# Two routed expert passes around multi-head attention over sixteen sequences

A Trainium2 kernel in raw Bass, and a series of changes to it. Each change is traced through the code, then its result is given.

The kernel routes 32 token tiles to eight experts, runs attention over sixteen sequences, routes the tokens again in three lots, and runs the experts a second time over 39 padded tiles per pass. In the first pass gpsimd gathers rows into `Xs`, PE, ACT and DVE compute one expert tile at a time, and sync stores each result from a ring of output slots to `mid`, from where gpsimd's `fetch` brings it back into `X`. After gpsimd's loop over the attention groups, `place` writes each token's row from `XX` to its slot in `slots`, sync's `fetch_tile` loads expert tiles into the 15-slot ring `Xs2`, and `scatter` sends the second-pass outputs to `out`. All engines run their own instruction streams, and only hand-written semaphores order them. `y_ready` counts finished outputs over both passes, while `y_kept`, `y_out`, `lot_out` and `x2_in` count completed DMAs.

## The inputs

The reference program's inputs, by name, type and shape:

~~~text
L0_attn_x: float32 [16, 256, 128]
L0_attn_wq: float32 [128, 128]
L0_attn_wk: float32 [128, 128]
L0_attn_wv: float32 [128, 128]
L0_attn_wproj: float32 [128, 128]
L0_attn_g_rms: float32 [8]
L0_ffn_Wr: float32 [8, 128]
L0_ffn_br: float32 [8]
L0_ffn_W1: float32 [8, 512, 128]
L0_ffn_b1: float32 [8, 512]
L0_ffn_W2: float32 [8, 128, 512]
L0_ffn_b2: float32 [8, 128]
~~~

## The kernel

This version passes the check below. Parts that the changes do not touch are left out, as marked.

~~~python
import concourse.bass as bass
from concourse import mybir
from contextlib import ExitStack
import numpy as np
P = 128
SEQ_TILES = 2
N_SEQ = 16
N_TILES = N_SEQ * SEQ_TILES
T = SEQ_TILES * P
N_HEAD = 16
HD = P // N_HEAD
N_EXP = 8
D_FF = 512
FC = D_FF // P
EPS = 1e-5
S_TILES = N_TILES + N_EXP - 1
N_PAIR = N_TILES // 2
CH = 4
N_CHUNK = N_TILES // CH
GH = 4
N_GRP = N_HEAD // GH
R_XS = 7
R_WS = 3
R_YS = 6
R_Y2 = 8
LEAD = 5
SPLIT = 3 * HD
R_QK = 8
R_V = 5
MAX_LEAD = 6
QKT_LEAD = 7
FIRST = -20
N_LOT = 1 + N_CHUNK
ROW = P + 3
ROW_STEP = P + 16
CAP = N_TILES * P + P
R_X2 = 15
ROUTE_LOTS = ((0, 18), (18, 26), (26, 32))
POOL_NORM_AT = 41
POOL_LOGITS_AT = 44
NORM_AT = {56: 1}
INVERSE_AT = {43: 0, 57: 1}
LOGITS_AT = {57: 1}
HOT_AT = {46: 0, 57: 1}
PICK_AT = {47: 0, 57: 1}
SEEN_AT = {48: 0, 57: 1}
RANK_AT = {51: 0, 59: 1}
PLACE_AT = {51: 0, 59: 1}
PLACE_FROM = {0: 51, 1: 60}
PLACE_TILE = 10
CATCH_UP = 3
TABLE_AT = 60
FULL = ROUTE_LOTS[1][1] - N_EXP + 1
TAIL = 65
DRAIN_AT = 50
LATE_LOADS = 3
DRAIN_FIRST = {1: (65,)}
DRAIN_SECOND = {2: (66, 67), 3: (68,)}
LAST = {"moments": 4, "variance": 5, "inverse": 6, "logits": 6, "hot": 7, "seen": 8, "rank": 10, "place": 9,
        "ends": 10, "gaps": 11, "experts": 12, "offsets": 13}
XN4_LATE = -2
HIGH_AT = {-12: 0, -5: 1}
GATHER_STEP = [-14, -14, -10, -10, -9, -5, -3, -1, -6, -3, -2, 1, 2, 5, 6, 9, 10, 13, 14, 17, 18, 21, 22, 25]
def program(nc, x, wqkvT, wpT, g_rms, wrT, br, w1T, b1, w2T, b2,
            ident, before, ones, expert_rank, tile_start, rope_cos, rope_sin, out):
    F32, F32R, I32, BF16 = mybir.dt.float32, mybir.dt.float32r, mybir.dt.int32, mybir.dt.bfloat16
    ALU, ACT, AX = mybir.AluOpType, mybir.ActivationFunctionType, mybir.AxisListType.X
    ds = bass.ds
    rows = nc.dram_tensor("rows", [N_TILES * P, ROW_STEP], F32).ap()
    slots = nc.dram_tensor("slots", [N_EXP * CAP + P, ROW], F32).ap()
    mid = nc.dram_tensor("mid", [S_TILES * P, P], F32).ap()
# ... lines 72 to 74 left out
    with ctx:
        def sb(name, shape, dt=F32):
            return ctx.enter_context(nc.sbuf_tensor(name, shape, dt))
        def pb(name, shape=(P, 512), dt=F32):
            return ctx.enter_context(nc.psum_tensor(name, list(shape), dt))
        def sem(name):
            return ctx.enter_context(nc.semaphore(name))
        XX = sb("XX", [P, N_TILES, ROW_STEP])
        X, Rstd, NegMr, Id = XX[:, :, 0:P], XX[:, :, P], XX[:, :, P + 1], XX[:, :, P + 2].bitcast(I32)
        XN = sb("XN", [P, 2 * SEQ_TILES, P])
# ... lines 85 to 97 left out
        I = sb("I", [P, P])
# ... lines 99 to 135 left out
        Done = sb("Done", [P, N_EXP + 1])
        Run = sb("Run", [P, len(ROUTE_LOTS), N_EXP])
        Place = sb("Place", [P, N_TILES, N_EXP])
        Mod = sb("Mod", [P, N_TILES], I32)
# ... lines 140 to 152 left out
        Xs = sb("Xs", [P, R_XS, ROW])
        Xs2 = AtCol[:].rearrange("p b d i -> p (b d i)").bitcast(F32)[:, 0:R_X2 * ROW].rearrange("p (u r) -> p u r", r=ROW)
        Xr = sb("Xr", [P, 2, P])
        Pt = sb("Pt", [P, 2, GH, SEQ_TILES, T])
        XT = Pt[:].rearrange("p u h c t -> p (u h c t)").rearrange("p (c x) -> p c x", c=N_CHUNK)
# ... lines 158 to 160 left out
        Bs = sb("Bs", [P, 2, FC])
        HsT = sb("HsT", [P, 2, FC, P])
        Ys = sb("Ys", [P, R_YS, P])
        QkRaw = sb("QkRaw", [P, 2, SEQ_TILES, 2 * P + N_EXP])
        Vg = sb("Vg", [P, R_V, SEQ_TILES, N_GRP, GH * 32 + HD + 1])
        Sq = sb("Sq", [P, 2, 2, SEQ_TILES, P])
        LgT = Sq[:].rearrange("p u q t d -> p u (q t d)")
        Ss = sb("Ss", [P, 2, SEQ_TILES * 2 * N_HEAD])
        Rr = sb("Rr", [P, 2, SEQ_TILES * 2 * N_HEAD])
        Rot = sb("Rot", [P, 2, 2, SEQ_TILES, P])
        RotB = sb("RotB", [P, 2, SEQ_TILES, P])
        Rn = sb("Rn", [P, 2, SEQ_TILES * 2 * N_HEAD, HD])
        Ys2 = Rn[:].rearrange("p u n d -> p (u n d)").rearrange("p (u r) -> p u r", r=P)
        Zero = sb("Zero", [P, HD])
        HL = sb("HL", [P, 2, 2, SEQ_TILES, N_HEAD, 4, HD], F32R)
        QkT = sb("QkT", [P, R_QK, 2, T], F32R)
        Smax = sb("Smax", [P, 2, SEQ_TILES, P])
        NmaxT = sb("NmaxT", [P, 2, T], F32R)
        YuT = sb("YuT", [P, N_GRP, T])
        Rden = sb("Rden", [P, SEQ_TILES * N_HEAD // 2, 2])
        Yn = sb("Yn", [P, SEQ_TILES, P])
        YnT = sb("YnT", [P, T])
        PS = pb("PS", [P, 8, 512])
        x_in = [sem(f"x_in{c}") for c in range(N_CHUNK)]
        turn_in = sem("turn_in")
# ... lines 186 to 210 left out
        xr_ready = sem("xr_ready")
        x2_in = [sem(f"x2_in{u}") for u in range(R_X2)]
        sent_out = sem("sent_out")
        sent_ready = sem("sent_ready")
        lot_out = [sem(f"lot_out{i}") for i in range(len(ROUTE_LOTS))]
        lot_ready = sem("lot_ready")
        lg_terms = sem("lg_terms")
# ... lines 218 to 234 left out
        xs_in = [sem(f"xs_in{u}") for u in range(R_XS)]
        ws_ready = sem("ws_ready")
        xsT_ps = sem("xsT_ps")
        xsT_ready = sem("xsT_ready")
        bs_ready = sem("bs_ready")
        xb_ready = sem("xb_ready")
        h_ps = sem("h_ps")
        hA_ready = sem("hA_ready")
        hB_ready = sem("hB_ready")
        y_ps = sem("y_ps")
        y_ready = sem("y_ready")
        y_kept = [sem(f"y_kept{u}") for u in range(R_YS)]
        y_out = [sem(f"y_out{u}") for u in range(R_Y2)]
        mid_in = [sem(f"mid_in{i}") for i in range(N_LOT + 1)]
        lot_stats = sem("lot_stats")
        lot_terms = sem("lot_terms")
        xn_seq = sem("xn_seq")
        filled6 = sem("filled6")
        emptied6 = sem("emptied6")
        filled7 = sem("filled7")
        emptied7 = sem("emptied7")
        ss_sum = sem("ss_sum")
        ss_ready = sem("ss_ready")
        ln_ready = sem("ln_ready")
        rr_ready = sem("rr_ready")
# ... lines 260 to 267 left out
        score_ps = sem("score_ps")
        exp_ready = sem("exp_ready")
        rden_ready = sem("rden_ready")
        const_done = sem("const_done")
        block = ctx.enter_context(nc.Block())
        N_ALL = N_SEQ * N_GRP
        N_CONST = 16
        END = N_ALL + 5
        LOT = [None, slice(0, 2), slice(2, CH)] + [slice(CH * c, CH * c + CH) for c in range(1, N_CHUNK)]
        LN = [slice(0, N_TILES)] + LOT[1:] + [slice(a, b) for a, b in ROUTE_LOTS]
        STATS_AT = {(-15, -4, 1)[c - 1] if c < 4 else 8 * c - 26: c + 2 for c in range(1, N_CHUNK)}
        ROOT_AT = {(-14, -3, 2)[c - 1] if c < 4 else 8 * c - 23: c + 2 for c in range(1, N_CHUNK)}
        POOL_LOTS = 6
        EARLY = 8
        GATHER_AT = {}
        for j in range(EARLY, N_TILES):
            GATHER_AT.setdefault(GATHER_STEP[j - EARLY], []).append(j)
        FILL = {-18: 40, -16: 1, -14: 4, -13: 0, -12: 3, -10: 4, -9: 3, -8: 3, -7: 4, -6: 3, -5: 2, -4: 2, -3: 1, -2: 2, -1: 1}
        def lot(j):
            return 1 if j < 2 else 2 + j // CH if j >= CH else 2
        TURN_BANKS, LGT_BANKS, LG_BANKS = (0, 1, 4), (2, 3), (6, 5)
        COL_TILES = N_TILES // 2
        HIGH, LOW = ((0, slice(0, 3, 2)), (1, slice(0, 2))), ((0, 1), (1, 2))
        def group(m):
            return 0 <= m < N_ALL
        def seq(n, lead):
            b, r = divmod(n + lead, N_GRP)
            return b if r == 0 and 0 <= b < N_SEQ else -1
        def score_bank(m, pair):
            return 4 if pair else 0 if m % 2 and group(m + MAX_LEAD) else 2
        def max_bank(m, pair):
            return 2 * ((m + pair) % 2)
        use6, use7 = {}, {}
        for n in range(FIRST, END):
            for what, lead in (("yb", -5), ("nmaxT", 2), ("proj", -8)):
                if seq(n, lead) >= 0:
                    use7[what, seq(n, lead)] = len(use7) + 1
            if seq(n, -7) >= 0 or seq(n, 17) >= 0:
                use7["turn", n] = len(use7) + 1
            if group(n - 1) and n % 2 == 0:
                use6["yu", n // 2 - 1] = len(use6) + 1
            for what, lead in (("qkv0", 16), ("qkv1", 14)):
                if seq(n, lead) >= 0:
                    use6[what, seq(n, lead)] = len(use6) + 1
            if group(n + QKT_LEAD):
                use7["qkT", n + QKT_LEAD] = len(use7) + 1
            if n in RANK_AT:
                use6["rank", RANK_AT[n]] = len(use6) + 1
        use7["rank", len(ROUTE_LOTS) - 1] = len(use7) + 1
        rank_sems = {i: (filled6, emptied6, use6["rank", i]) for i in RANK_AT.values()}
        rank_sems[len(ROUTE_LOTS) - 1] = filled7, emptied7, use7["rank", len(ROUTE_LOTS) - 1]
        def rank_bank(i):
            return 6 if i in RANK_AT.values() else 7
        def xt_bank(n):
            return n % 2 if n < S_TILES else 0
        def y_bank(n):
            return 6 + n % 2 if n < S_TILES else 1
        def tile_expert(k, t):
            return (Exp2I if k and t >= FULL else ExpI)[0:1, t:t + 1]
        def count(n, u, ring):
            return len([t for t in range(n + 1) if t % ring == u])
        @block.sync
        def _(sp):
            for dst, src in ((I, ident), (Wr, wrT)):
                sp.dma_start(dst[:], src).then_inc(turn_in, 16)
            for c in range(N_CHUNK):
                a, b = c * CH, (c + 1) * CH
                sp.dma_start(X[:, a:b, :], x_tiles[:, a:b, :]).then_inc(x_in[c], 16)
            for dst, src in ((Ones, ones), (Br, br.partition_broadcast(P)), (Before, before),
                             (Rank, expert_rank), (Start, tile_start.rearrange("a t -> (a t)").partition_broadcast(P))):
                sp.dma_start(dst[:], src).then_inc(route_in, 16)
            sp.dma_start(B1rows[:], b1.rearrange("(r p) -> r p", p=P)).then_inc(b1_in, 16)
            half = N_EXP * D_FF // 2
# ... lines 341 to 359 left out
                sp.dma_start(slots[N_EXP * CAP:N_EXP * CAP + P, :], Sent[:]).then_inc(sent_out, 16)
            for s in range(S_TILES):
                sp.wait_ge(y_ready, s + 1)
                sp.dma_start(mid[s * P:(s + 1) * P, :], Ys[:, s % R_YS, :]).then_inc(y_kept[s % R_YS], 16)
                if s == LATE_LOADS:
                    late_loads()
            for b in range(N_SEQ):
                sp.wait_ge(emptied7, use7["nmaxT", b])
                for g in range(N_GRP):
                    sp.dma_start(QkT[SPLIT:P:32, (N_GRP * b + g) % R_QK, 0, :].bitcast(F32),
                                 NmaxT[g:P:32, b % 2, :].bitcast(F32)).then_inc(max_in[(N_GRP * b + g) % R_QK], 16)
            def fetch_tile(t):
                if t >= R_X2:
                    sp.wait_ge(y_out[(t - R_X2) % R_Y2], 16 * count(t - R_X2, (t - R_X2) % R_Y2, R_Y2))
                first = sp.value_load(OffI[0:1, t:t + 1], min_val=0, max_val=N_EXP * CAP)
                sp.dma_start(Xs2[:, t % R_X2, :], slots[ds(first, P), :]).then_inc(x2_in[t % R_X2], 16)
            sp.wait_ge(offs_ready, 1)
            for i in range(2):
                sp.wait_ge(lot_out[i], 16 * (ROUTE_LOTS[i][1] - ROUTE_LOTS[i][0]))
            for t in range(FULL):
                fetch_tile(t)
            sp.wait_ge(sent_ready, 1)
            for e in range(N_EXP):
                first = sp.value_load(SentI[0:1, e:e + 1], min_val=0, max_val=N_EXP * CAP - P)
                sp.dma_start(slots[ds(first, P), :], Sent[:]).then_inc(sent_out, 16)
            sp.wait_ge(offs_ready, 2)
            sp.wait_ge(sent_out, 16 * (N_EXP + 1))
            sp.wait_ge(lot_out[2], 16 * (ROUTE_LOTS[2][1] - ROUTE_LOTS[2][0]))
            for t in range(FULL, S_TILES):
                fetch_tile(t)
            for u in range(R_Y2):
                sp.wait_ge(y_out[u], 16 * count(S_TILES - 1, u, R_Y2))
        @block.gpsimd
        def _(pool):
            nc.gpsimd.iota(Col[:], [[1, P], [0, 2]], channel_multiplier=0, allow_small_or_imprecise_dtypes=True).then_inc(const_done, 1)
            nc.gpsimd.iota(Tile[:], [[1, S_TILES], [0, 2]], channel_multiplier=0, allow_small_or_imprecise_dtypes=True).then_inc(const_done, 1)
            nc.gpsimd.memset(XX[:, :, ROW:ROW_STEP], 0.0).then_inc(const_done, 1)
            nc.gpsimd.iota(FromEnd[:], [[-1, N_TILES]], base=N_TILES, channel_multiplier=0, allow_small_or_imprecise_dtypes=True).then_inc(const_done, 1)
            nc.gpsimd.iota(Row[:], [[0, 1]], channel_multiplier=1, allow_small_or_imprecise_dtypes=True).then_inc(const_done, 1)
            nc.gpsimd.memset(Xs[:], 0.0).then_inc(const_done, 1)
            nc.gpsimd.memset(Smax[:], 0.0).then_inc(const_done, 1)
            nc.gpsimd.memset(HL[:, :, :, :, :, 3, :].rearrange("p u q t h d -> p (u q t h) d").bitcast(F32), 0.0).then_inc(const_done, 1)
            nc.gpsimd.memset(Vg[:], 0.0).then_inc(const_done, 1)
            nc.gpsimd.iota(Region[:], [[CAP, N_EXP]], channel_multiplier=0, allow_small_or_imprecise_dtypes=True).then_inc(const_done, 1)
# ... lines 404 to 412 left out
            def gather_all():
                def gather(t):
                    u = t % R_XS
                    if t >= R_XS:
                        pool.wait_ge(y_ready, t - R_XS + 1)
                    pool.indirect_dma_start(
                        Xs[:, u, 0:P + 2], None, rows,
                        bass.IndirectOffsetOnAxis(ap=TokI[:, t:t + 1], axis=0),
                        bounds_check=N_TILES * P - 1, oob_is_err=False).then_inc(xs_in[u], 16)
                pool.wait_ge(tok_ready, 1)
                for c in range(N_CHUNK):
                    pool.wait_ge(rows_out[c], 16)
                for t in range(S_TILES):
                    gather(t)
            def place(i, j):
                if j == ROUTE_LOTS[i][0]:
                    pool.wait_ge(lot_ready, i + 1)
                if i in PLACE_FROM:
                    pool.wait_ge(exp_ready, 2 * PLACE_FROM[i] + 1 + j - ROUTE_LOTS[i][0])
                pool.indirect_dma_start(
                    slots, bass.IndirectOffsetOnAxis(ap=SlotI[:, j:j + 1], axis=0),
                    XX[:, j, 0:ROW], None,
                    bounds_check=N_EXP * CAP - 1, oob_is_err=False).then_inc(lot_out[i], 16)
            def scatter(t):
                pool.wait_ge(y_ready, S_TILES + t + 1)
                pool.indirect_dma_start(
                    out, bass.IndirectOffsetOnAxis(ap=Xs2[:, t % R_X2, P + 2:P + 3].bitcast(I32), axis=0),
                    Ys2[:, t % R_Y2, :], None,
                    bounds_check=N_TILES * P - 1, oob_is_err=False).then_inc(y_out[t % R_Y2], 16)
            def fetch(j):
                pool.indirect_dma_start(
                    X[:, j, :], None, mid,
                    bass.IndirectOffsetOnAxis(ap=SlotI[:, j:j + 1], axis=0),
                    bounds_check=S_TILES * P - 1, oob_is_err=False).then_inc(mid_in[lot(j)], 16)
            def lot_layernorm(i):
                r = LN[i]
                pt, ps = nc.gpsimd.tensor_tensor, nc.gpsimd.tensor_scalar
                done = 3 * (i - POOL_LOTS)
                if i <= N_LOT:
                    pool.wait_ge(lot_stats, i)
                else:
                    pool.wait_ge(stats_done, N_CHUNK + r.stop // SEQ_TILES)
                pt(Dm[:, r], St[:, r, 1], St[:, r, 4], ALU.subtract)
                pt(Mean[:, r], St[:, r, 1], St[:, r, 4], ALU.add)
                pt(Var[:, r], St[:, r, 2], St[:, r, 5], ALU.add).then_inc(lot_terms, 1)
                pool.wait_ge(lot_terms, done + 1)
                pt(Dm[:, r], Dm[:, r], Dm[:, r], ALU.mult).then_inc(lot_terms, 1)
                ps(Mean[:, r], Mean[:, r], 0.5, None, ALU.mult)
                ps(Var[:, r], Var[:, r], 1.0 / P, EPS, ALU.mult, ALU.add)
                pool.wait_ge(lot_terms, done + 2)
                ps(Dm[:, r], Dm[:, r], 0.25, None, ALU.mult).then_inc(lot_terms, 1)
                pool.wait_ge(lot_terms, done + 3)
                pt(Var[:, r], Var[:, r], Dm[:, r], ALU.add).then_inc(ln_var, 1)
            gather_all()
            for u in range(R_YS):
                pool.wait_ge(y_kept[u], 16 * count(S_TILES - 1, u, R_YS))
            for j in range(EARLY):
                fetch(j)
            pool.wait_ge(tables_ready, 1)
            def rope(b, tt):
                u = b % 2
                pool.wait_ge(emptied6, use6[f"qkv{tt}", b])
                if b >= 2:
                    pool.wait_ge(rn_ready, b - 1)
                if b >= 1:
                    pool.wait_ge(rot_ready, SEQ_TILES * (b - 1) + tt + 1)
                heads = QkRaw[:, u, tt, 0:2 * P].rearrange("p (q h d) -> p q h d", q=2, d=HD)
                nc.gpsimd.tensor_tensor(Rot[:, u, :, tt, :].rearrange("p q (h d) -> p q h d", d=HD), heads,
# ... lines 481 to 496 left out
            def split(b):
# ... lines 498 to 502 left out
                n = SEQ_TILES * N_HEAD
                if b >= len(HIGH_AT):
                    for qk, slots in HIGH:
                        hl = HL[:, u, qk].rearrange("p t h s d -> p (t h) s d")
                        last = nc.gpsimd.tensor_tensor(hl[:, :, slots, :],
                                                       Rn[:, u, n * qk:n * qk + n].unsqueeze(2).to_broadcast([P, n, 2, HD]),
                                                       Zero[:].unsqueeze(1).unsqueeze(1).to_broadcast([P, n, 2, HD]), ALU.add)
                    last.then_inc(hi_ready, 1)
                pool.wait_ge(hi_ready, b + 1)
                for qk, lo in LOW:
                    hl = HL[:, u, qk].rearrange("p t h s d -> p (t h) s d")
                    last = nc.gpsimd.tensor_tensor(hl[:, :, lo, :], Rn[:, u, n * qk:n * qk + n],
                                                   hl[:, :, 0, :].bitcast(F32), ALU.subtract)
                last.then_inc(hl_ready, 1)
            def lot_logits():
                r = slice(*ROUTE_LOTS[0])
                shape = [P, r.stop - r.start, N_EXP]
                pool.wait_ge(ln_rstd, N_LOT + 2)
# ... lines 521 to 523 left out
                pool.wait_ge(lg_terms, 2)
                nc.gpsimd.tensor_scalar(NegMr[:, r], NegMr[:, r], -1.0, None, ALU.mult).then_inc(ln_shift, 1)
                nc.gpsimd.tensor_tensor(Lg[:, r], Lg[:, r], Br[:].unsqueeze(1).to_broadcast(shape), ALU.add).then_inc(lg_ready, 1)
            for n in range(FIRST, END):
# ... lines 528 to 535 left out
                for j in GATHER_AT.get(n, ()):
                    fetch(j)
                if n == POOL_NORM_AT:
                    lot_layernorm(N_LOT + 1)
                if n == POOL_LOGITS_AT:
                    lot_logits()
                if n == DRAIN_AT:
                    nc.gpsimd.drain()
            for i in range(2):
                for j in range(*ROUTE_LOTS[i]):
                    place(i, j)
            nc.gpsimd.drain()
            first, stop = ROUTE_LOTS[2]
            held = PLACE_TILE + stop - first
            for t in range(PLACE_TILE):
                scatter(t)
            for j in range(first, stop):
                pool.wait_ge(y_ready, S_TILES + PLACE_TILE + j - first)
                place(2, j)
            for t in range(PLACE_TILE, S_TILES):
                now = held + (t - PLACE_TILE) - (t - PLACE_TILE) // CATCH_UP
                pool.wait_ge(y_ready, S_TILES + min(max(now, t + 1), S_TILES))
                scatter(t)
        @block.tensor
        def _(pe):
            def turn_chunk(c):
                pe.wait_ge(x_in[c], 16)
                if c >= len(TURN_BANKS):
                    pe.wait_ge(xnT_ready, c - len(TURN_BANKS) + 1)
                for u in range(CH):
                    last = nc.tensor.transpose(PS[:, TURN_BANKS[c % len(TURN_BANKS)], u * P:(u + 1) * P], X[:, CH * c + u, :], I[:])
                last.then_inc(xnT_ps, 1)
            def logits(r):
                pe.wait_ge(xnT_ready, CH * (r + 1))
                for i in range(CH):
                    last = nc.tensor.matmul(PS[32 * i:32 * i + 32, LGT_BANKS[r], :], Wr32[:], XT[:, CH * r + i, :],
                                            start=True, stop=True)
                last.then_inc(lgT_ps, 1)
            def turn_logits(r):
                pe.wait_ge(lgT_ready, r + 1)
                for u in range(CH):
                    last = nc.tensor.transpose(PS[:, LG_BANKS[r], u * P:(u + 1) * P], LgT[:, r, u * P:(u + 1) * P], I[:])
                last.then_inc(logits_ps, 1)
            def totals():
                pe.wait_ge(totals_ready, 1)
                tot = Seen[:, N_TILES - 1, :]
                nc.tensor.matmul(PS[:, 3, 0:N_EXP], Before[:], tot, start=True, stop=True)
                nc.tensor.matmul(PS[:, 3, N_EXP:2 * N_EXP], Ones[:], tot, start=True, stop=True).then_inc(counts_ps, 1)
            def rank(i):
# ... lines 585 to 588 left out
                if i:
                    nc.tensor.matmul(PS[:, bank, 0:N_EXP], Ones[:], Run[:, i - 1, :], start=True, stop=False)
                last = nc.tensor.matmul(PS[:, bank, 0:N_EXP], Before[:], Seen[:, ROUTE_LOTS[i][1] - 1, :], start=(i == 0), stop=True)
                last = nc.tensor.matmul(PS[:, bank, N_EXP:2 * N_EXP], Ones[:], Run[:, i, :], start=True, stop=True)
                last.then_inc(filled, 1)
# ... lines 594 to 602 left out
            def experts(k):
                K0 = k * S_TILES
                def x_transpose(t):
                    n = K0 + t
                    pe.wait_ge(xr_ready, n + 1)
                    if n >= (1 if k else 2):
                        pe.wait_ge(xsT_ready, n if k else n - 1)
                    nc.tensor.transpose(PS[:, xt_bank(n), 0:P], Xr[:, n % 2, :], I[:]).then_inc(xsT_ps, 1)
                def up(t):
# ... lines 612 to 622 left out
                def down(t):
# ... lines 624 to 627 left out
                    if n >= (1 if k else 2):
                        pe.wait_ge(y_ready, n if k else n - 1)
                    for c in range(FC):
                        last = nc.tensor.matmul(PS[:, y_bank(n), 0:P], HsT[:, n % 2, c, :],
# ... lines 632 to 635 left out
                for t in range(S_TILES + 1):
# ... lines 637 to 650 left out
                    if t >= 1:
                        down(t - 1)
            def fill_const(count):
                for _ in range(count):
                    nc.tensor.matmul(PS[:, 7, :], Col[:, :, 0], Col[:].rearrange("p c i -> p (c i)").unsqueeze(1).to_broadcast([P, 2, 2 * P]),
                                     start=True, stop=True)
# ... lines 657 to 682 left out
            def project_qkv(b, tt):
                if tt == 0:
                    pe.wait_ge(emptied7, use7["turn", N_GRP * b - 17])
                if use6[f"qkv{tt}", b] > 1:
                    pe.wait_ge(emptied6, use6[f"qkv{tt}", b] - 1)
                nc.tensor.matmul(PS[:, 6, 0:3 * P + N_EXP], XnT[:, b % 2, tt * P:(tt + 1) * P], Wqkv[:],
                                 start=True, stop=True).then_inc(filled6, 1)
# ... lines 690 to 703 left out
            def max_scores(m, pair):
# ... lines 705 to 708 left out
                if pair == 1 and group(m - MAX_LEAD):
                    pe.wait_ge(exp_ready, 2 * (m - MAX_LEAD) + 1)
                elif pair == 1 and m:
                    pe.wait_ge(smax_ready, 2 * m - 1)
# ... lines 713 to 719 left out
            def max_transpose(b):
                pe.wait_ge(smax_ready, 2 * N_GRP * (b + 1))
                if not group(N_GRP * b - 2 + MAX_LEAD):
                    pe.wait_ge(emptied7, use7["nmaxT", b] - 1)
                for tt in range(SEQ_TILES):
                    last = nc.tensor.transpose(PS[:, 7, tt * P:(tt + 1) * P], Smax[:, b % 2, tt, :], I[:])
                last.then_inc(filled7, 1)
            def scores(m):
                b, g = divmod(m, N_GRP)
                pe.wait_ge(max_in[m % R_QK], 16 * (m // R_QK + 1))
                pe.wait_ge(smax_ready, min(2 * (m + MAX_LEAD - 1) + 1, 2 * N_ALL))
                if m:
                    pe.wait_ge(exp_ready, 2 * m)
                for c in range(SEQ_TILES):
                    for h in range(GH):
# ... lines 735 to 739 left out
            def values(m):
                b, g = divmod(m, N_GRP)
                if m == N_ALL - 1:
                        pe.wait_ge(exp_ready, 2 * m + 2)
                if m % 2 == 0 and use6["yu", m // 2] > 1:
                    pe.wait_ge(emptied6, use6["yu", m // 2] - 1)
# ... lines 746 to 779 left out
            def fill(n):
                for _ in range(FILL.get(n, 0)):
                    nc.tensor.matmul(PS[:, 5, :], Col[:, :, 0], Col[:].rearrange("p c i -> p (c i)").unsqueeze(1).to_broadcast([P, 2, 2 * P]),
                                     start=True, stop=True)
# ... lines 784 to 827 left out
        def _(act):
            def copy(dst, src):
                return nc.scalar.activation(dst, src, ACT.Copy)
# ... lines 831 to 838 left out
            def chunk_copy(c):
                act.wait_ge(xnT_ps, c + 1)
                copy(XT[:, c, :], PS[:, TURN_BANKS[c % len(TURN_BANKS)], :]).then_inc(xnT_ready, 1)
            def logits_copy(r):
                act.wait_ge(lgT_ps, r + 1)
                copy(LgT[:, r, :], PS[:, LGT_BANKS[r], :]).then_inc(lgT_ready, 1)
            def ids():
                act.wait_ge(at_tile, 1)
                act.wait_ge(const_done, N_CONST)
                nc.scalar.activation(Ids[:, :, 1, :, :], AtTile[:], ACT.Copy, scale=Row[:, 0:1]).then_inc(ids_ready, 1)
            def experts(k):
                K0 = k * S_TILES
                def x_evacuate(t):
                    n = K0 + t
                    act.wait_ge(xsT_ps, n + 1)
                    if n >= 2:
                        act.wait_ge(h_ps, n - 1)
                    copy(XsT[:, n % 2, :], PS[:, xt_bank(n), 0:P]).then_inc(xsT_ready, 1)
# ... lines 857 to 866 left out
                def w_copy(t):
                    n = K0 + t
                    e = act.value_load(tile_expert(k, t), min_val=0, max_val=N_EXP - 1)
                    if n >= R_WS:
                        act.wait_ge(h_ps, n - R_WS + 1)
                    copy(Ws[:, n % R_WS, :], W1[:, ds(e * D_FF, D_FF)]).then_inc(ws_ready, 1)
                def begin():
                    act.wait_ge(slots_ready, k + 1)
                    act.wait_ge(w1_in, 16 * 2)
                    for t in range(R_WS):
                        w_copy(t)
# ... lines 878 to 914 left out
            def exps(m, pair):
                if pair == 0:
                    act.wait_ge(score_ps, m + 1)
                nc.scalar.activation(Pt[:, m % 2, 2 * pair:2 * pair + 2, :, :].rearrange("p h c t -> p (h c t)"),
                                     PS[:, score_bank(m, pair):score_bank(m, pair) + 2, :].rearrange("p h t -> p (h t)"),
                                     ACT.Exp, bias=1.0).then_inc(exp_ready, 1)
            def yu_copy(j):
                b = j // 2
                act.wait_ge(filled6, use6["yu", j])
                if b >= 2:
                    act.wait_ge(filled7, use7["yb", b - 2])
                copy(YuT[:, j % N_GRP, :], PS[:, 6, 0:T]).then_inc(emptied6, 1)
            def max_copy(b):
                act.wait_ge(filled7, use7["nmaxT", b])
                if b >= 2:
                    act.wait_ge(score_ps, N_GRP * (b - 1))
                nc.scalar.activation(NmaxT[:, b % 2, :], PS[:, 7, 0:T], ACT.Copy, bias=-1.0, scale=-1.0).then_inc(emptied7, 1)
# ... lines 932 to 954 left out
            def qkT_copy(m):
                act.wait_ge(filled7, use7["qkT", m])
                if m >= R_QK:
                    act.wait_ge(score_ps, m - R_QK + 1)
                copy(QkT[:, m % R_QK].rearrange("p q t -> p (q t)"), PS[:, 7, :]).then_inc(emptied7, 1)
# ... lines 960 to 1006 left out
        def _(dve):
            def link(ins):
                links[0] += 1
                ins.then_inc(step_done, 1)
                dve.wait_ge(step_done, links[0])
            links = [0]
            tt_, ts_ = nc.vector.tensor_tensor, nc.vector.tensor_scalar
            def stats(r, done):
                for j in range(r.start, r.stop):
                    last = nc.vector.bn_stats(St[:, j, :], X[:, j, :])
                last.then_inc(done, 1)
            def moments(i):
                r = LN[i]
                if 1 <= i <= N_LOT:
                    dve.wait_ge(lot_stats, i)
                else:
                    dve.wait_ge(stats_done, N_CHUNK + (r.stop // SEQ_TILES if i else 0))
                tt_(Mean[:, r], St[:, r, 1], St[:, r, 4], ALU.add)
                tt_(Dm[:, r], St[:, r, 1], St[:, r, 4], ALU.subtract)
                link(tt_(Var[:, r], St[:, r, 2], St[:, r, 5], ALU.add))
# ... lines 1027 to 1033 left out
            def layernorm(i):
                moments(i)
                variance(i)
            def row_shift(i):
                r = slice(*ROUTE_LOTS[i - 1]) if i else slice(0, N_TILES)
                dve.wait_ge(ln_rstd, N_LOT + 1 + i if i else 1)
                nc.vector.scalar_tensor_tensor(out=NegMr[:, r], in0=Mean[:, r], scalar=-1.0, in1=Rstd[:, r],
                                               op0=ALU.mult, op1=ALU.mult).then_inc(ln_shift, 1)
            def scaled_logits(r, logits):
                shape = [P, r.stop - r.start, N_EXP]
                link(tt_(Lg[:, r], logits, Rstd[:, r].unsqueeze(2).to_broadcast(shape), ALU.mult))
                link(tt_(Lg[:, r], Lg[:, r], Br[:].unsqueeze(1).to_broadcast(shape), ALU.add))
# ... lines 1046 to 1052 left out
            def pick(r):
                shape = [P, r.stop - r.start, N_EXP]
                over_experts = lambda a: a.unsqueeze(2).to_broadcast(shape)
                ranks = Rank[:].unsqueeze(1).to_broadcast(shape)
                link(nc.vector.tensor_reduce(Mx[:, r], Lg[:, r], AX, ALU.max))
                link(tt_(Hot[:, r], ranks, over_experts(Mx[:, r]), ALU.is_equal))
            def seen(r):
                for e in range(N_EXP):
                    last = nc.vector.tensor_tensor_scan(Seen[:, r, e], OneCol[:, r], Hot[:, r, e], 0.0, ALU.mult, ALU.add)
                return last
            def slot_numbers(r):
                shape = [P, r.stop - r.start, N_EXP]
                link(tt_(Place[:, r], Seen[:, r], Base[:].unsqueeze(1).to_broadcast(shape), ALU.add))
                link(tt_(Place[:, r], Place[:, r], Hot[:, r], ALU.mult))
                link(nc.vector.tensor_reduce(SlotF[:, r], Place[:, r], AX, ALU.add))
                return nc.vector.tensor_copy(SlotI[:, r], SlotF[:, r])
            def whole_tiles(counts, up):
                shift = P.bit_length() - 1
                link(ts_(PadI[:], counts, float(P - 1 if up else 0), None, ALU.add))
                link(ts_(PadI[:], PadI[:], shift, shift, ALU.logical_shift_right, ALU.logical_shift_left))
                link(nc.vector.tensor_copy(Pad[:], PadI[:]))
            def ends():
                link(nc.vector.tensor_tensor_scan(End[:], OneCol[:, 0:N_EXP], Pad[:], 0.0, ALU.mult, ALU.add))
            def tile_experts(a, b, into):
                shape = [P, b - a, N_EXP]
                link(tt_(ExpC[:, a:b], End[:].unsqueeze(1).to_broadcast(shape),
                         Start[:, 0:b - a].unsqueeze(2).to_broadcast(shape), ALU.is_le))
                link(nc.vector.tensor_reduce(ExpF[:, a:b], ExpC[:, a:b], AX, ALU.add))
                return ts_(into[:, a:b], ExpF[:, a:b], float(N_EXP - 1), None, ALU.min)
            def tile_offsets(a, b):
                shape = [P, b - a, N_EXP]
                link(tt_(ExpC[:, a:b], ExpC[:, a:b], Gap[:].unsqueeze(1).to_broadcast(shape), ALU.mult))
                link(nc.vector.tensor_reduce(OffF[:, a:b], ExpC[:, a:b], AX, ALU.add))
                link(tt_(OffF[:, a:b], OffF[:, a:b], Start[:, 0:b - a], ALU.add))
            def lot_logits(i):
                r = slice(*ROUTE_LOTS[i])
                row_shift(i + 1)
                dve.wait_ge(emptied7, use7["proj", r.stop // SEQ_TILES - 1])
                scaled_logits(r, Lg[:, r])
# ... lines 1092 to 1109 left out
            def lot_place(i):
                filled, emptied, use = rank_sems[i]
                dve.wait_ge(emptied, use)
                slot_numbers(slice(*ROUTE_LOTS[i])).then_inc(lot_ready, 1)
            def full_table():
                whole_tiles(Counts[:], False)
# ... lines 1116 to 1124 left out
            def rest_ends():
                whole_tiles(Counts[:], True)
                link(tt_(Pad[:], Pad[:], Done[:, 0:N_EXP], ALU.subtract))
                ends()
            def rest_gaps():
                link(tt_(Gap[:], Done[:, 1:N_EXP + 1], Done[:, 0:N_EXP], ALU.subtract))
                link(tt_(Gap[:], Gap[:], Pad[:], ALU.subtract))
                link(ts_(Gap[:], Gap[:], float(CAP), None, ALU.add))
            def rest_experts():
                tile_experts(FULL, S_TILES, Exp2I).then_inc(slots_ready, 1)
            def rest_offsets():
                dve.wait_ge(slots_ready, 3)
                tile_offsets(FULL, S_TILES)
                ts_(OffI[:, FULL:S_TILES], OffF[:, FULL:S_TILES], Done[:, 0:1], float(N_EXP * CAP), ALU.add, ALU.min)\
                    .then_inc(offs_ready, 1)
            def route():
# ... lines 1141 to 1166 left out
                def pairs(v):
                    return v.rearrange("p (b i) -> p b i", i=2).unsqueeze(2)
                wide = [P, N_PAIR, S_TILES, 2]
                tt_(AtTile[:], Tile[:].unsqueeze(1).to_broadcast(wide), pairs(DivF[:]).to_broadcast(wide), ALU.is_equal).then_inc(at_tile, 1)
# ... lines 1171 to 1179 left out
                link(nc.vector.scalar_tensor_tensor(out=TokF[:], in0=PS[:, 3, 0:S_TILES], scalar=-float(P), in1=TokLo[:],
                                                    op0=ALU.mult, op1=ALU.add))
                ts_(TokI[:], TokF[:], float(N_TILES * P), None, ALU.add).then_inc(tok_ready, 1)
                dve.wait_ge(b1_ready, 1)
                dve.wait_ge(b2_in, 16)
                ts_(B2[:], B2[:], 0.5, None, ALU.mult).then_inc(b2_ready, 1)
                dve.wait_ge(b2_ready, 1)
            def experts(k):
                K0 = k * S_TILES
                def scale(t):
                    n = K0 + t
                    u, ring, sems, xs = (t % R_X2, R_X2, x2_in, Xs2) if k else (t % R_XS, R_XS, xs_in, Xs)
                    dve.wait_ge(sems[u], 16 * (t // ring + 1))
                    if n >= 2:
                        dve.wait_ge(xsT_ps, n - 1)
                    ts_(Xr[:, n % 2, :], xs[:, u, 0:P], xs[:, u, P:P + 1], xs[:, u, P + 1:P + 2],
                        ALU.mult, ALU.add).then_inc(xr_ready, 1)
                def load(t):
# ... lines 1198 to 1202 left out
                    nc.vector.tensor_copy(Bs[:, n % 2, :], B1T[:, ds(e * FC, FC)]).then_inc(bs_ready, 1)
                    xs = Xs2[:, t % R_X2, 0:P] if k else Xs[:, t % R_XS, 0:P]
                    tt_(xs, xs, B2[:, ds(e * P, P)], ALU.add).then_inc(xb_ready, 1)
                def relu(t):
                    n = K0 + t
                    dve.wait_ge(h_ps, n + 1)
                    dve.wait_ge(bs_ready, n + 1)
                    if n >= 2:
                        dve.wait_ge(y_ps, n - 1)
                    for c in range(2, FC):
                        last = ts_(HsT[:, n % 2, c, :], PS[:, 3 + 2 * (n % 2), (c - 2) * P:(c - 1) * P],
                                   Bs[:, n % 2, c:c + 1], 0.0, ALU.add, ALU.max)
                    last.then_inc(hB_ready, 1)
                def output(t):
                    n = K0 + t
                    dve.wait_ge(y_ps, n + 1)
                    dve.wait_ge(xb_ready, n + 1)
                    if k and t >= R_Y2:
                        dve.wait_ge(y_out[t % R_Y2], 16 * count(t - R_Y2, t % R_Y2, R_Y2))
                    if not k and t >= R_YS:
                        dve.wait_ge(y_kept[t % R_YS], 16 * count(t - R_YS, t % R_YS, R_YS))
                    ys = Ys2[:, t % R_Y2, :] if k else Ys[:, t % R_YS, :]
                    xs = Xs2[:, t % R_X2, 0:P] if k else Xs[:, t % R_XS, 0:P]
                    nc.vector.scalar_tensor_tensor(out=ys, in0=PS[:, y_bank(n), 0:P], scalar=0.5, in1=xs,
                                                   op0=ALU.mult, op1=ALU.add).then_inc(y_ready, 1)
                scale(0)
                scale(1)
                load(0)
                for t in range(S_TILES + 1):
                    if t < S_TILES:
                        relu(t)
                    if t + 2 < S_TILES:
                        scale(t + 2)
                    if t + 1 < S_TILES:
                        if k and t + 1 == FULL:
                            dve.wait_ge(slots_ready, 3)
                        load(t + 1)
# ... lines 1240 to 1245 left out
            def reload(i):
                dve.wait_ge(mid_in[i], 16 * (LOT[i].stop - LOT[i].start))
                stats(LOT[i], lot_stats)
# ... lines 1249 to 1265 left out
            for qk in range(2):
                scale = HD ** -0.5 if qk == 0 else 1.0
                for a, c in ((0, half), (half, 0)):
                    wide = [P, SEQ_TILES, half]
# ... lines 1270 to 1314 left out
            def maxima(m, pair):
# ... lines 1316 to 1320 left out
                nc.vector.tensor_reduce(Smax[:, b % 2, :, at:at + 33:32].rearrange("p t h -> p h t"),
                                        PS[:, max_bank(m, pair):max_bank(m, pair) + 2, :].rearrange("p h (t s) -> p h t s", s=T),
                                        AX, ALU.max).then_inc(smax_ready, 1)
            def y_normalise(b):
                dve.wait_ge(filled7, use7["yb", b])
# ... lines 1326 to 1418 left out
def kernel(**inputs):
    import concourse.bacc as bacc
    from concourse.bass_utils import run_bass_kernel_spmd
    def lay(a):
        return np.ascontiguousarray(a)
# ... lines 1424 to 1426 left out
    def bf16(v):
        import ml_dtypes
        return v.astype(ml_dtypes.bfloat16).astype(np.float32).reshape(SEQ_TILES, P, HD // 2).transpose(1, 0, 2)
    cos, sin = bf16(np.cos(freqs)), bf16(np.sin(freqs))
    row = np.arange(P)
    arrays = {
# ... lines 1433 to 1445 left out
        "expert_rank": np.tile(N_EXP - np.arange(N_EXP, dtype=np.float32), (P, 1)),
# ... lines 1447 to 1451 left out
    args = [nc.dram_tensor(n, v.shape, mybir.dt.from_np(v.dtype), kind="ExternalInput").ap() for n, v in arrays.items()]
    out = nc.dram_tensor("out", (N_TILES * P, P), mybir.dt.float32, kind="ExternalOutput").ap()
# ... lines 1454 to 1457 left out
~~~

## The check

Each version is built for the chip and then run in the instruction-level simulator with its race detector on. The run must end, and the outputs must be finite and agree with the reference within bounds. A version can fail by a data race (a PSUM bank conflict among them), a semaphore race, a deadlock, NaN or inf, wrong values, a read of memory that it has not written, or a refusal by the build. The simulator fills memory that was never written with NaN and refuses most reads of bytes that still belong to an earlier tile.

## Change 1, to the kernel above

~~~diff
--- before.py
+++ after.py
@@ -170,7 +170,6 @@
         Rot = sb("Rot", [P, 2, 2, SEQ_TILES, P])
         RotB = sb("RotB", [P, 2, SEQ_TILES, P])
         Rn = sb("Rn", [P, 2, SEQ_TILES * 2 * N_HEAD, HD])
-        Ys2 = Rn[:].rearrange("p u n d -> p (u n d)").rearrange("p (u r) -> p u r", r=P)
         Zero = sb("Zero", [P, HD])
         HL = sb("HL", [P, 2, 2, SEQ_TILES, N_HEAD, 4, HD], F32R)
         QkT = sb("QkT", [P, R_QK, 2, T], F32R)
@@ -244,7 +243,7 @@
         y_ps = sem("y_ps")
         y_ready = sem("y_ready")
         y_kept = [sem(f"y_kept{u}") for u in range(R_YS)]
-        y_out = [sem(f"y_out{u}") for u in range(R_Y2)]
+        y_out = [sem(f"y_out{u}") for u in range(R_YS)]
         mid_in = [sem(f"mid_in{i}") for i in range(N_LOT + 1)]
         lot_stats = sem("lot_stats")
         lot_terms = sem("lot_terms")
@@ -324,8 +323,8 @@
             return 6 + n % 2 if n < S_TILES else 1
         def tile_expert(k, t):
             return (Exp2I if k and t >= FULL else ExpI)[0:1, t:t + 1]
-        def count(n, u, ring):
-            return len([t for t in range(n + 1) if t % ring == u])
+        def count(first, n, u):
+            return len([t for t in range(first, n + 1) if t % R_YS == u])
         @block.sync
         def _(sp):
             for dst, src in ((I, ident), (Wr, wrT)):
@@ -369,8 +368,9 @@
                     sp.dma_start(QkT[SPLIT:P:32, (N_GRP * b + g) % R_QK, 0, :].bitcast(F32),
                                  NmaxT[g:P:32, b % 2, :].bitcast(F32)).then_inc(max_in[(N_GRP * b + g) % R_QK], 16)
             def fetch_tile(t):
+                n = S_TILES + t
                 if t >= R_X2:
-                    sp.wait_ge(y_out[(t - R_X2) % R_Y2], 16 * count(t - R_X2, (t - R_X2) % R_Y2, R_Y2))
+                    sp.wait_ge(y_out[(n - R_X2) % R_YS], 16 * count(S_TILES, n - R_X2, (n - R_X2) % R_YS))
                 first = sp.value_load(OffI[0:1, t:t + 1], min_val=0, max_val=N_EXP * CAP)
                 sp.dma_start(Xs2[:, t % R_X2, :], slots[ds(first, P), :]).then_inc(x2_in[t % R_X2], 16)
             sp.wait_ge(offs_ready, 1)
@@ -387,8 +387,8 @@
             sp.wait_ge(lot_out[2], 16 * (ROUTE_LOTS[2][1] - ROUTE_LOTS[2][0]))
             for t in range(FULL, S_TILES):
                 fetch_tile(t)
-            for u in range(R_Y2):
-                sp.wait_ge(y_out[u], 16 * count(S_TILES - 1, u, R_Y2))
+            for u in range(R_YS):
+                sp.wait_ge(y_out[u], 16 * count(S_TILES, 2 * S_TILES - 1, u))
         @block.gpsimd
         def _(pool):
             nc.gpsimd.iota(Col[:], [[1, P], [0, 2]], channel_multiplier=0, allow_small_or_imprecise_dtypes=True).then_inc(const_done, 1)
@@ -434,11 +434,12 @@
                     XX[:, j, 0:ROW], None,
                     bounds_check=N_EXP * CAP - 1, oob_is_err=False).then_inc(lot_out[i], 16)
             def scatter(t):
-                pool.wait_ge(y_ready, S_TILES + t + 1)
+                n = S_TILES + t
+                pool.wait_ge(y_ready, n + 1)
                 pool.indirect_dma_start(
                     out, bass.IndirectOffsetOnAxis(ap=Xs2[:, t % R_X2, P + 2:P + 3].bitcast(I32), axis=0),
-                    Ys2[:, t % R_Y2, :], None,
-                    bounds_check=N_TILES * P - 1, oob_is_err=False).then_inc(y_out[t % R_Y2], 16)
+                    Ys[:, n % R_YS, :], None,
+                    bounds_check=N_TILES * P - 1, oob_is_err=False).then_inc(y_out[n % R_YS], 16)
             def fetch(j):
                 pool.indirect_dma_start(
                     X[:, j, :], None, mid,
@@ -465,7 +466,7 @@
                 pt(Var[:, r], Var[:, r], Dm[:, r], ALU.add).then_inc(ln_var, 1)
             gather_all()
             for u in range(R_YS):
-                pool.wait_ge(y_kept[u], 16 * count(S_TILES - 1, u, R_YS))
+                pool.wait_ge(y_kept[u], 16 * count(0, S_TILES - 1, u))
             for j in range(EARLY):
                 fetch(j)
             pool.wait_ge(tables_ready, 1)
@@ -1217,13 +1218,13 @@
                     n = K0 + t
                     dve.wait_ge(y_ps, n + 1)
                     dve.wait_ge(xb_ready, n + 1)
-                    if k and t >= R_Y2:
-                        dve.wait_ge(y_out[t % R_Y2], 16 * count(t - R_Y2, t % R_Y2, R_Y2))
-                    if not k and t >= R_YS:
-                        dve.wait_ge(y_kept[t % R_YS], 16 * count(t - R_YS, t % R_YS, R_YS))
-                    ys = Ys2[:, t % R_Y2, :] if k else Ys[:, t % R_YS, :]
+                    if n >= R_YS:
+                        if n - R_YS < S_TILES:
+                            dve.wait_ge(y_kept[n % R_YS], 16 * count(0, n - R_YS, n % R_YS))
+                        else:
+                            dve.wait_ge(y_out[n % R_YS], 16 * count(S_TILES, n - R_YS, n % R_YS))
                     xs = Xs2[:, t % R_X2, 0:P] if k else Xs[:, t % R_XS, 0:P]
-                    nc.vector.scalar_tensor_tensor(out=ys, in0=PS[:, y_bank(n), 0:P], scalar=0.5, in1=xs,
+                    nc.vector.scalar_tensor_tensor(out=Ys[:, n % R_YS, :], in0=PS[:, y_bank(n), 0:P], scalar=0.5, in1=xs,
                                                    op0=ALU.mult, op1=ALU.add).then_inc(y_ready, 1)
                 scale(0)
                 scale(1)
~~~

The change drops Ys2 and its eight-slot ring, so second-pass outputs go through Ys, numbered on from the first pass, with y_out and count reshaped to R_YS. Two things are to be checked: whether output waits until the DMA that last read its Ys slot has completed, in either pass, and whether the y_ready totals that gpsimd awaits before later scatters can be reached with six slots.

In `output`, n runs from 0 to 77 and the slot is `n % R_YS`. For n of 6 to 44 the slot's last reader is sync's store of tile n − 6 to `mid`. The wait asks for 16 times `count(0, n - R_YS, n % R_YS)`, every store issued on that slot so far, since the next one, if any, needs this output's own `y_ready`. From n = 45 the reader is the scatter of n − 6, which increments `y_out[n % R_YS]`, and the count starts at 39. Each write therefore follows the completed read, across the passes too: n = 39 waits for the store of tile 33.

On gpsimd ten scatters come first, so outputs through n = 54 have slots and `y_ready` can reach 55. The six `place(2, j)` calls await 49 to 54. At t = 10 `now` is 16, a total of 55. Later, scatters through t − 1 allow 39 + t + 6, while `now` is t + 6 less (t − 10) // 3. Tiles from `FULL` = 19 need `lot_out[2]`, whose six DMAs are issued before the wait at t = 10. Every total can be reached.

Verdict: it passes the check.

Result: the version passed the check.

## Change 2, on top of change 1

~~~diff
--- before.py
+++ after.py
@@ -22,7 +22,6 @@
 R_XS = 7
 R_WS = 3
 R_YS = 6
-R_Y2 = 8
 LEAD = 5
 SPLIT = 3 * HD
 R_QK = 8
@@ -427,8 +426,6 @@
             def place(i, j):
                 if j == ROUTE_LOTS[i][0]:
                     pool.wait_ge(lot_ready, i + 1)
-                if i in PLACE_FROM:
-                    pool.wait_ge(exp_ready, 2 * PLACE_FROM[i] + 1 + j - ROUTE_LOTS[i][0])
                 pool.indirect_dma_start(
                     slots, bass.IndirectOffsetOnAxis(ap=SlotI[:, j:j + 1], axis=0),
                     XX[:, j, 0:ROW], None,
@@ -546,16 +543,11 @@
                 for j in range(*ROUTE_LOTS[i]):
                     place(i, j)
             nc.gpsimd.drain()
-            first, stop = ROUTE_LOTS[2]
-            held = PLACE_TILE + stop - first
-            for t in range(PLACE_TILE):
-                scatter(t)
-            for j in range(first, stop):
-                pool.wait_ge(y_ready, S_TILES + PLACE_TILE + j - first)
-                place(2, j)
-            for t in range(PLACE_TILE, S_TILES):
-                now = held + (t - PLACE_TILE) - (t - PLACE_TILE) // CATCH_UP
-                pool.wait_ge(y_ready, S_TILES + min(max(now, t + 1), S_TILES))
+            last = list(range(*ROUTE_LOTS[2]))
+            for t in range(S_TILES):
+                for _ in range(2):
+                    if t > LAST["place"] and last:
+                        place(2, last.pop(0))
                 scatter(t)
         @block.tensor
         def _(pe):
~~~

The change removes the exp_ready wait from place and the y_ready holds around the last lot, interleaving the last lot's place calls with scatter, and deletes R_Y2. Two things are to be checked: whether lot_ready alone orders place after everything it reads has been written, and whether all of the last lot is placed without a scatter ahead of it needing tiles that await lot_out[2].

`place` reads `SlotI[:, j]` and `XX[:, j, 0:ROW]`. `lot_ready` is raised by the copy into `SlotI` that ends `slot_numbers`. Upstream, `bn_stats` reads `X`, `moments` waits for those statistics, and `row_shift` waits for `ln_rstd` and writes `NegMr` before `scaled_logits` uses `Rstd`. For lot 0 gpsimd's own `lot_logits` writes `NegMr`, with a drain at `DRAIN_AT` before any `place`. The removed wait counted `exps`, which write only `Pt` and none of these operands.

`last` holds tiles 26 to 31, and `LAST["place"]` is 9, so two are placed at each of t = 10, 11 and 12. Only scatters 0 to 11 stand ahead of the final placement. `scatter(11)` awaits `y_ready` 51, the output of tile 11, whose slot `scatter(5)` frees. Even with `scale(t + 2)` running ahead, that needs tiles through 14, which of the `lot_out` semaphores await `lot_out[0]` and `lot_out[1]` alone; sync first awaits `lot_out[2]` before tile 19. At the wait for the third `lot_ready`, ten scatters are issued, so slots are free through n = 54. All six placements go out.

Verdict: it passes the check.

Result: the version passed the check.

## Change 3, on top of change 2

~~~diff
--- before.py
+++ after.py
@@ -46,8 +46,6 @@
 RANK_AT = {51: 0, 59: 1}
 PLACE_AT = {51: 0, 59: 1}
 PLACE_FROM = {0: 51, 1: 60}
-PLACE_TILE = 10
-CATCH_UP = 3
 TABLE_AT = 60
 FULL = ROUTE_LOTS[1][1] - N_EXP + 1
 TAIL = 65
@@ -426,6 +424,8 @@
             def place(i, j):
                 if j == ROUTE_LOTS[i][0]:
                     pool.wait_ge(lot_ready, i + 1)
+                if i in PLACE_FROM:
+                    pool.wait_ge(exp_ready, 2 * PLACE_FROM[i] + 1 + j - ROUTE_LOTS[i][0])
                 pool.indirect_dma_start(
                     slots, bass.IndirectOffsetOnAxis(ap=SlotI[:, j:j + 1], axis=0),
                     XX[:, j, 0:ROW], None,
~~~

The change puts the exp_ready wait back into place for the lots in PLACE_FROM and deletes the constants PLACE_TILE and CATCH_UP. Two things are to be checked: whether every exp_ready value that place awaits is reached without depending on a later gpsimd instruction, and whether no remaining line reads PLACE_TILE or CATCH_UP.

`PLACE_FROM` holds 51 for lot 0 and 60 for lot 1. Lot 0's 18 calls await `exp_ready` 103 to 120, and lot 1's eight calls await 121 to 128. `exps(m, pair)` adds one per call, 64 groups of two pairs giving 128, and PE awaits the same 128 in `values` for the last group. These `place` calls stand after gpsimd's loop over n, so `rope` and `split` are issued by then. `exps` waits for `score_ps`, and `scores` waits for `max_in`, `smax_ready` and `exp_ready`. Sync issues the copies behind `max_in` ahead of its waits for `offs_ready` and `lot_out`. None of these waits names `lot_out` or `y_out`, the semaphores that gpsimd's later DMAs raise, and the kernel above, which passed, holds the same calls by the same wait, so every value arrives.

The tail of the version it starts from works with `last`, `LAST["place"]` and `scatter`. Neither `PLACE_TILE` nor `CATCH_UP` is read there or in `place`, and `PLACE_FROM`, which `place` does read, stays defined. Lot 2 is not a key of it, so `place(2, ...)` itself waits for `lot_ready` only, and its six calls end before `scatter(12)`.

Verdict: it passes the check.

Result: the version passed the check.

## Change 4, on top of change 2

~~~diff
--- before.py
+++ after.py
@@ -46,8 +46,6 @@
 RANK_AT = {51: 0, 59: 1}
 PLACE_AT = {51: 0, 59: 1}
 PLACE_FROM = {0: 51, 1: 60}
-PLACE_TILE = 10
-CATCH_UP = 3
 TABLE_AT = 60
 FULL = ROUTE_LOTS[1][1] - N_EXP + 1
 TAIL = 65
@@ -426,6 +424,8 @@
             def place(i, j):
                 if j == ROUTE_LOTS[i][0]:
                     pool.wait_ge(lot_ready, i + 1)
+                if i in PLACE_FROM:
+                    pool.wait_ge(exp_ready, 2 * PLACE_FROM[i] + 1 + j - ROUTE_LOTS[i][0])
                 pool.indirect_dma_start(
                     slots, bass.IndirectOffsetOnAxis(ap=SlotI[:, j:j + 1], axis=0),
                     XX[:, j, 0:ROW], None,
@@ -463,7 +463,7 @@
                 pt(Var[:, r], Var[:, r], Dm[:, r], ALU.add).then_inc(ln_var, 1)
             gather_all()
             for u in range(R_YS):
-                pool.wait_ge(y_kept[u], 16 * count(0, S_TILES - 1, u))
+                pool.wait_ge(y_kept[u], 16 * count(S_TILES - 1, u, R_YS))
             for j in range(EARLY):
                 fetch(j)
             pool.wait_ge(tables_ready, 1)
~~~

The change restores the exp_ready wait in place, deletes PLACE_TILE and CATCH_UP, and rewrites the arguments of count in the y_kept wait before the first fetch. Two things are to be checked: whether every exp_ready value that place awaits can be reached, and whether the y_kept waits cover all writes to mid before fetch reads it.

Lot 0 awaits `exp_ready` 103 to 120 and lot 1 awaits 121 to 128. `exps` adds one for each of 64 groups and two pairs, 128 in all, and the calls follow gpsimd's whole loop over n. `scores`, which feeds `exps`, waits for nothing that `place` or `scatter` raises. These values are reached.

`count` takes `first`, `n` and `u`. The call `count(S_TILES - 1, u, R_YS)` makes `first` 38 and `n` the slot number, at most 5, so `range(first, n + 1)` is empty and each `y_kept[u]` wait asks for 0. What gpsimd still knows comes from `gather(38)`, which awaits `y_ready` 32. By then `output` has waited for the stores of tiles 0 to 25 only.

Stores of tiles 26 to 38 are thus unordered against `fetch(0)`, which may read any row of `mid`. On `y_kept[4]`, to take one slot, the stores of tiles 4, 10, 16 and 22 are covered and those of 28 and 34 are not. They run on sync's queue and `fetch` on gpsimd's, and the Trainium skill ("DMA: Bandwidth & Descriptors") gives a completion wait as the only order between two DMAs. The read of `mid` races with those writes, and stale rows can enter `X`.

Verdict: it fails with a data race.

Result: the version failed with a data race.

~~~text
RaceCondition: Single-core race (core 0)
READ(mid) without proper synchronization with prior op WRITE(mid) that updates y_kept4 to 80, but this READ only waited on y_kept4 >= 64. Both are SDMA packets (numbered per (queue, engine) ring, over the whole run, in the order their producers registered them): prior is packets on HWDGE queue of SP (qSPDynamicHW) engines 0,1,2,3,4,5,6,7,8,9,10,11,12,13,14,15 (#79 on engine 0); current is packet #39 on SWDGE queue 0 (qPoolDynamic) engine 0: different DMA queues, and nothing but a waited semaphore orders packets across queues. Remedy: wait the earlier DMA's semaphore before issuing the later on [cut]
[cut]
~~~

## Change 5, on top of change 2

~~~diff
--- before.py
+++ after.py
@@ -45,9 +45,7 @@
 SEEN_AT = {48: 0, 57: 1}
 RANK_AT = {51: 0, 59: 1}
 PLACE_AT = {51: 0, 59: 1}
-PLACE_FROM = {0: 51, 1: 60}
-PLACE_TILE = 10
-CATCH_UP = 3
+PLACE_AHEAD = 1
 TABLE_AT = 60
 FULL = ROUTE_LOTS[1][1] - N_EXP + 1
 TAIL = 65
@@ -424,8 +422,11 @@
                 for t in range(S_TILES):
                     gather(t)
             def place(i, j):
-                if j == ROUTE_LOTS[i][0]:
+                done = j - ROUTE_LOTS[i][0]
+                if done == 0:
                     pool.wait_ge(lot_ready, i + 1)
+                if i < 2 and done > PLACE_AHEAD:
+                    pool.wait_ge(lot_out[i], 16 * (done - PLACE_AHEAD))
                 pool.indirect_dma_start(
                     slots, bass.IndirectOffsetOnAxis(ap=SlotI[:, j:j + 1], axis=0),
                     XX[:, j, 0:ROW], None,
~~~

The change replaces three constants by PLACE_AHEAD and makes place, for the first two lots, wait on lot_out[i] for earlier scatters of the same lot. Two things are to be checked: whether a wait for part of the total of lot_out[i] is well defined with several DMAs in flight on that semaphore, and whether each awaited value comes from DMAs already issued.

In `place`, `done` is the position within the lot and `PLACE_AHEAD` is 1. The calls with `done` 0 and 1 issue their DMAs with no wait on `lot_out[i]`. The call with `done` 2 then awaits 16 while two DMAs, each adding 16 to that one semaphore, may both be in flight. The Trainium skill ("DMA: Bandwidth & Descriptors") states that engines finish independently and that a later DMA's increments can fill an earlier one's count. The value 16 can thus come from the first DMA or from the second. Every further call repeats this, awaiting 16 · (`done` − 1) with `done` DMAs issued. The wait is not well defined, and lot 0's third placement is the first to meet it: a semaphore race on `lot_out[0]`.

The values themselves are always reached, because 16 · `done` increments are already on their way. No printed line of this version reads the three deleted names.

A chip would not be harmed. The wait guards no buffer; `place` reads data that `lot_ready` has released, and sync awaits the full 18 and eight DMAs before `fetch_tile`. The check's rule is broken all the same.

Verdict: it fails with a semaphore race.

Result: the version failed with a semaphore race.

~~~text
SemaphoreRace: Pool (I-1715) waits for semaphore $152 lot_out0 >= 16, which can be met by Pool (I-1709) (incremented it to 16) and also by Pool (I-1712) (incremented it to 32): on hardware the wait may pass after either.
~~~

## Change 6, to the kernel above

~~~diff
--- before.py
+++ after.py
@@ -324,8 +324,8 @@
             return 6 + n % 2 if n < S_TILES else 1
         def tile_expert(k, t):
             return (Exp2I if k and t >= FULL else ExpI)[0:1, t:t + 1]
-        def count(n, u, ring):
-            return len([t for t in range(n + 1) if t % ring == u])
+        def count(first, n, u):
+            return len([t for t in range(first, n + 1) if t % R_YS == u])
         @block.sync
         def _(sp):
             for dst, src in ((I, ident), (Wr, wrT)):
~~~

The change gives count the parameters first, n and u, with the ring length fixed at R_YS, and leaves its callers as printed. Two things are to be checked: whether the arguments at each call yield the number of DMAs that the y_kept or y_out wait must cover, and whether a fixed R_YS fits the y_out semaphores, which are indexed by R_Y2.

The new `count` reads its arguments as `first`, `n`, `u`, while the callers pass a last index, a slot and a ring length. In the first pass `output` calls `count(t - R_YS, t % R_YS, R_YS)`. The third argument becomes the residue looked for, and `t % R_YS == 6` holds for no t, so the result is 0 for every tile. Take t = 6: sync stores slot 0 of `Ys` to `mid` for tile 0, and DVE is about to overwrite that slot. Its wait on `y_kept[0]` asks for 0 where one store, 16 increments, must be covered. The store was issued after `y_ready` 1, but that count does not tell of its completion, as a wait for 16 on `y_kept[0]` would. The write into `Ys` races with the store's read.

The `y_out` callers pass `R_Y2` = 8 as the residue, which no value modulo 6 equals, so those waits are 0 as well. A fixed ring of six would also miscount semaphores indexed modulo 8. They belong to the second pass, and gpsimd's empty `y_kept` waits come after `gather(38)`, which needs `y_ready` 32. Slot 0 of `Ys` is therefore met first.

Verdict: it fails with a data race.

Result: the version failed with a data race.

~~~text
RaceCondition: Single-core race (core 0)
WRITE(Ys) without proper synchronization with prior op READ(Ys) that updates y_kept0 to 16, but this WRITE only waited on y_kept0 >= 0. The prior op is SDMA packets on HWDGE queue of SP (qSPDynamicHW) engines 0,1,2,3,4,5,6,7,8,9,10,11,12,13,14,15 (#29 on engine 0).
Prior Instruction I-84 :  SP DMACopy wait:S[y_ready]>=1 out=[dt.float32@mid_set:[[128, 128], [1, 128]]] in=[dt.float32@Ys_set:[[768, 128], [1, 128]]] queue=qSPDynamicHW mode=Copy oob_is_err=True cce_op=AluOpType.bypass single_packet=False ant_dge_precooked=True  update:S[y_kept0]+=16
[cut]
~~~
